# Extra tensor-engine matmuls before and after the attention-and-routing loop and at the start of the routed-expert phase

A Trainium2 kernel in raw Bass, reviewed for correctness before it was run.

## The reference

~~~python
import numpy as np
import jax
import jax.numpy as jnp
def _softmax(x, axis=-1):
    return jax.nn.softmax(x, axis=axis)
def _gelu(x):
    return jax.nn.gelu(x, approximate=True)
def _silu(x):
    return jax.nn.silu(x)
def _sigmoid(x):
    return jax.nn.sigmoid(x)
def _layernorm(x, axis=-1, eps=1e-05):
    m = jnp.mean(x, axis=axis, keepdims=True)
    v = jnp.var(x, axis=axis, keepdims=True)
    return (x - m) / jnp.sqrt(v + eps)
def _scatter_add(tgt, idx, src, axis=0):
    return tgt.at[idx].add(src)
def _segment_sum(src, seg, n):
    return jax.ops.segment_sum(src, seg, n)
kernel_name = 'mk_vit_tower_d2_tok_img512_r4_8483b6'
def setup_inputs(seed: int=0):
    np.random.seed(seed)
    _w = jnp.asarray
    def _rec_inputs():
        import jax
        import jax.numpy as jnp
        _rk = jax.random.key(seed)
        x = -0.000356955 + 1 * jax.random.normal(jax.random.fold_in(_rk, 1), (64, 3, 224, 224), jnp.float32)
        return x
    x = _rec_inputs()
    def _L0_tok_setup():
        import jax, jax.numpy as jnp
        import numpy as np
        key = jax.random.key(seed)
        k1, k2, k3 = jax.random.split(key, 3)
        B, C, H, W = (128, 3, 224, 224)
        E, p = (128, 16)
        K = C * p * p
        img = jax.random.normal(k1, (B, C, H, W), dtype=jnp.float32)
        w = jax.random.normal(k2, (E, K), dtype=jnp.float32) * (1.0 / np.sqrt(K))
        b = jax.random.normal(k3, (E,), dtype=jnp.float32)
        return {'img': img, 'w': w, 'b': b, 'patch_size': p}
    _L0_tok_all = _L0_tok_setup()
    _L0_tok_in = {k: v for k, v in _L0_tok_all.items() if k in ('w', 'b')}
    del _L0_tok_all
    def _L0_attn_setup():
        import jax, jax.numpy as jnp
        import numpy as np
        EPS = 1e-05
        def _act_quant(x):
            scale = 127.0 / jnp.clip(jnp.max(jnp.abs(x), axis=-1, keepdims=True), EPS)
            return jnp.clip(jnp.round(x * scale), -128.0, 127.0) / scale
        def _weight_quant(w):
            scale = 1.0 / jnp.clip(jnp.mean(jnp.abs(w)), EPS)
            return jnp.clip(jnp.round(w * scale), -1.0, 1.0) / scale
        def _bitlinear(x, w):
            xq = x + jax.lax.stop_gradient(_act_quant(x) - x)
            wq = w + jax.lax.stop_gradient(_weight_quant(w) - w)
            return jnp.einsum('bsd,od->bso', xq, wq)
        key = jax.random.key(seed)
        k1, k2, k3, k4 = jax.random.split(key, 4)
        B, S, D = (8, 512, 128)
        x = jax.random.normal(k1, (B, S, D), dtype=jnp.float32)
        s = (1.0 / D) ** 0.5
        Wq = jax.random.normal(k2, (D, D), dtype=jnp.float32) * s
        Wk = jax.random.normal(k3, (D, D), dtype=jnp.float32) * s
        Wv = jax.random.normal(k4, (D, D), dtype=jnp.float32) * s
        return {'x': x, 'Wq': Wq, 'Wk': Wk, 'Wv': Wv}
    _L0_attn_all = _L0_attn_setup()
    _L0_attn_in = {k: v for k, v in _L0_attn_all.items() if k in ('Wq', 'Wk', 'Wv')}
    del _L0_attn_all
    def _L0_ffn_setup():
        import jax, jax.numpy as jnp
        import numpy as np
        B, T, D = (4, 2048, 128)
        E, F, CAP = (8, 512, 1024)
        key = jax.random.key(seed)
        ks = jax.random.split(key, 6)
        s = 0.02
        return {'x': jax.random.normal(ks[0], (B, T, D), dtype=jnp.float32), 'Wr': jax.random.normal(ks[1], (D, E), dtype=jnp.float32) * s, 'W1': jax.random.normal(ks[2], (E, D, F), dtype=jnp.float32) * s, 'b1': jax.random.normal(ks[3], (E, F), dtype=jnp.float32) * s, 'W2': jax.random.normal(ks[4], (E, F, D), dtype=jnp.float32) * s, 'b2': jax.random.normal(ks[5], (E, D), dtype=jnp.float32) * s}
    _L0_ffn_all = _L0_ffn_setup()
    _L0_ffn_in = {k: v for k, v in _L0_ffn_all.items() if k in ('Wr', 'W1', 'b1', 'W2', 'b2')}
    del _L0_ffn_all
    def _L1_attn_setup():
        import jax, jax.numpy as jnp
        import numpy as np
        EMB = 128
        HEADS = 8
        HEAD_DIM = EMB // HEADS
        LN_EPS = 1e-05
        def _layernorm(v, gamma, beta):
            mu = jnp.mean(v, axis=-1, keepdims=True)
            var = jnp.var(v, axis=-1, keepdims=True)
            return (v - mu) * jax.lax.rsqrt(var + LN_EPS) * gamma + beta
        key = jax.random.key(seed)
        ks = jax.random.split(key, 7)
        b, t, e = (2, 768, EMB)
        x = jax.random.normal(ks[0], (b, t, e), dtype=jnp.float32)
        scale = 0.02
        Wq = jax.random.normal(ks[1], (e, e), dtype=jnp.float32) * scale
        Wk = jax.random.normal(ks[2], (e, e), dtype=jnp.float32) * scale
        Wv = jax.random.normal(ks[3], (e, e), dtype=jnp.float32) * scale
        Wo = jax.random.normal(ks[4], (e, e), dtype=jnp.float32) * scale
        bo = jnp.zeros((e,), dtype=jnp.float32)
        q_gamma = jnp.ones((HEAD_DIM,), dtype=jnp.float32)
        q_beta = jnp.zeros((HEAD_DIM,), dtype=jnp.float32)
        k_gamma = jnp.ones((HEAD_DIM,), dtype=jnp.float32)
        k_beta = jnp.zeros((HEAD_DIM,), dtype=jnp.float32)
        return {'x': x, 'Wq': Wq, 'Wk': Wk, 'Wv': Wv, 'Wo': Wo, 'bo': bo, 'q_gamma': q_gamma, 'q_beta': q_beta, 'k_gamma': k_gamma, 'k_beta': k_beta}
    _L1_attn_all = _L1_attn_setup()
    _L1_attn_in = {k: v for k, v in _L1_attn_all.items() if k in ('Wq', 'Wk', 'Wv', 'Wo', 'bo', 'q_gamma', 'q_beta', 'k_gamma', 'k_beta')}
    del _L1_attn_all
    def _L1_ffn_setup():
        import jax, jax.numpy as jnp
        import numpy as np
        H = 128
        FF = 4 * H
        E = 8
        K = 2
        B, S = (4, 1024)
        key = jax.random.key(seed)
        ks = jax.random.split(key, 4)
        s = 0.02
        return {'x': jax.random.normal(ks[0], (B, S, H), dtype=jnp.float32), 'Wg': jax.random.normal(ks[1], (H, E), dtype=jnp.float32) * s, 'bg': jnp.zeros((E,), dtype=jnp.float32), 'W1': jax.random.normal(ks[2], (E, H, FF), dtype=jnp.float32) * s, 'b1': jnp.zeros((E, FF), dtype=jnp.float32), 'W2': jax.random.normal(ks[3], (E, FF, H), dtype=jnp.float32) * s, 'b2': jnp.zeros((E, H), dtype=jnp.float32)}
    _L1_ffn_all = _L1_ffn_setup()
    _L1_ffn_in = {k: v for k, v in _L1_ffn_all.items() if k in ('Wg', 'bg', 'W1', 'b1', 'W2', 'b2')}
    del _L1_ffn_all
    return {'x': x, 'L0_tok_w': _L0_tok_in['w'], 'L0_tok_b': _L0_tok_in['b'], 'L0_attn_Wq': _L0_attn_in['Wq'], 'L0_attn_Wk': _L0_attn_in['Wk'], 'L0_attn_Wv': _L0_attn_in['Wv'], 'L0_ffn_Wr': _L0_ffn_in['Wr'], 'L0_ffn_W1': _L0_ffn_in['W1'], 'L0_ffn_b1': _L0_ffn_in['b1'], 'L0_ffn_W2': _L0_ffn_in['W2'], 'L0_ffn_b2': _L0_ffn_in['b2'], 'L1_attn_Wq': _L1_attn_in['Wq'], 'L1_attn_Wk': _L1_attn_in['Wk'], 'L1_attn_Wv': _L1_attn_in['Wv'], 'L1_attn_Wo': _L1_attn_in['Wo'], 'L1_attn_bo': _L1_attn_in['bo'], 'L1_attn_q_gamma': _L1_attn_in['q_gamma'], 'L1_attn_q_beta': _L1_attn_in['q_beta'], 'L1_attn_k_gamma': _L1_attn_in['k_gamma'], 'L1_attn_k_beta': _L1_attn_in['k_beta'], 'L1_ffn_Wg': _L1_ffn_in['Wg'], 'L1_ffn_bg': _L1_ffn_in['bg'], 'L1_ffn_W1': _L1_ffn_in['W1'], 'L1_ffn_b1': _L1_ffn_in['b1'], 'L1_ffn_W2': _L1_ffn_in['W2'], 'L1_ffn_b2': _L1_ffn_in['b2']}
def reference(x, L0_tok_w, L0_tok_b, L0_attn_Wq, L0_attn_Wk, L0_attn_Wv, L0_ffn_Wr, L0_ffn_W1, L0_ffn_b1, L0_ffn_W2, L0_ffn_b2, L1_attn_Wq, L1_attn_Wk, L1_attn_Wv, L1_attn_Wo, L1_attn_bo, L1_attn_q_gamma, L1_attn_q_beta, L1_attn_k_gamma, L1_attn_k_beta, L1_ffn_Wg, L1_ffn_bg, L1_ffn_W1, L1_ffn_b1, L1_ffn_W2, L1_ffn_b2):
    import jax
    import jax.numpy as jnp
    def _L0_tok_ref(img, w, b, patch_size):
        import jax, jax.numpy as jnp
        import numpy as np
        B, C, H, W = img.shape
        p = patch_size
        Hp, Wp = (H // p, W // p)
        S = Hp * Wp
        patches = img.reshape(B, C, Hp, p, Wp, p)
        patches = patches.transpose(0, 2, 4, 1, 3, 5).reshape(B, S, C * p * p)
        out = jnp.einsum('bsk,ek->bse', patches, w) + b
        return out
    def _L0_attn_ref(x, Wq, Wk, Wv):
        import jax, jax.numpy as jnp
        import numpy as np
        EPS = 1e-05
        def _act_quant(x):
            scale = 127.0 / jnp.clip(jnp.max(jnp.abs(x), axis=-1, keepdims=True), EPS)
            return jnp.clip(jnp.round(x * scale), -128.0, 127.0) / scale
        def _weight_quant(w):
            scale = 1.0 / jnp.clip(jnp.mean(jnp.abs(w)), EPS)
            return jnp.clip(jnp.round(w * scale), -1.0, 1.0) / scale
        def _bitlinear(x, w):
            xq = x + jax.lax.stop_gradient(_act_quant(x) - x)
            wq = w + jax.lax.stop_gradient(_weight_quant(w) - w)
            return jnp.einsum('bsd,od->bso', xq, wq)
        B, S, D = x.shape
        q = _bitlinear(x, Wq)
        k = _bitlinear(x, Wk)
        v = _bitlinear(x, Wv)
        scores = jnp.einsum('bqd,bkd->bqk', q, k) * B ** (-0.5)
        causal = jnp.tril(jnp.ones((S, S), dtype=bool))
        scores = jnp.where(causal, scores, -jnp.inf)
        attn = jax.nn.softmax(scores, axis=-1)
        return jnp.einsum('bqk,bkd->bqd', attn, v)
    def _L0_ffn_ref(x, Wr, W1, b1, W2, b2):
        import jax, jax.numpy as jnp
        import numpy as np
        B, T, D = (4, 2048, 128)
        E, F, CAP = (8, 512, 1024)
        Bb, Tt, Dd = x.shape
        N = Bb * Tt
        C = min(CAP, N)
        x_flat = x.reshape(N, Dd)
        logits = x_flat @ Wr
        probs = jax.nn.softmax(logits, axis=0)
        vals, idx = jax.lax.top_k(probs.T, C)
        selected = x_flat[idx]
        h = jax.nn.gelu(jnp.einsum('ecd,edf->ecf', selected, W1) + b1[:, None, :], approximate=False)
        out_e = jnp.einsum('ecf,efd->ecd', h, W2) + b2[:, None, :]
        weighted = vals[..., None] * out_e
        output = jnp.zeros_like(x_flat).at[idx.reshape(-1)].add(weighted.reshape(-1, Dd))
        return output.reshape(Bb, Tt, Dd)
    def _L1_attn_ref(x, Wq, Wk, Wv, Wo, bo, q_gamma, q_beta, k_gamma, k_beta):
        import jax, jax.numpy as jnp
        import numpy as np
        EMB = 128
        HEADS = 8
        HEAD_DIM = EMB // HEADS
        LN_EPS = 1e-05
        def _layernorm(v, gamma, beta):
            mu = jnp.mean(v, axis=-1, keepdims=True)
            var = jnp.var(v, axis=-1, keepdims=True)
            return (v - mu) * jax.lax.rsqrt(var + LN_EPS) * gamma + beta
        b, t, e = x.shape
        h, s = (HEADS, HEAD_DIM)
        q = (x @ Wq.T).reshape(b, t, h, s)
        k = (x @ Wk.T).reshape(b, t, h, s)
        v = (x @ Wv.T).reshape(b, t, h, s)
        q = _layernorm(q, q_gamma, q_beta)
        k = _layernorm(k, k_gamma, k_beta)
        scale = 1.0 / jnp.sqrt(jnp.float32(s))
        scores = jnp.einsum('bqhs,bkhs->bhqk', q, k) * scale
        rows = jnp.arange(t)[:, None]
        cols = jnp.arange(t)[None, :]
        scores = jnp.where(cols > rows, -jnp.inf, scores)
        attn = jax.nn.softmax(scores, axis=-1)
        out = jnp.einsum('bhqk,bkhs->bqhs', attn, v).reshape(b, t, e)
        return out @ Wo.T + bo
    def _L1_ffn_ref(x, Wg, bg, W1, b1, W2, b2):
        import jax, jax.numpy as jnp
        import numpy as np
        H = 128
        FF = 4 * H
        E = 8
        K = 2
        B, S = (4, 1024)
        logits = x @ Wg + bg
        w, idx = jax.lax.top_k(logits, K)
        w = jax.nn.softmax(w, axis=-1)
        h = jax.nn.silu(jnp.einsum('bsh,ehf->ebsf', x, W1) + b1[:, None, None, :])
        y = jnp.einsum('ebsf,efh->ebsh', h, W2) + b2[:, None, None, :]
        comb = jnp.einsum('bske,bsk->ebs', jax.nn.one_hot(idx, E, dtype=x.dtype), w)
        return jnp.einsum('ebsh,ebs->bsh', y, comb)
    h = _L0_tok_ref(x, L0_tok_w, L0_tok_b, 16)
    h = h + _L0_attn_ref(_layernorm(h, axis=-1), L0_attn_Wq, L0_attn_Wk, L0_attn_Wv)
    h = h + _L0_ffn_ref(_layernorm(h, axis=-1), L0_ffn_Wr, L0_ffn_W1, L0_ffn_b1, L0_ffn_W2, L0_ffn_b2)
    h = h + _L1_attn_ref(_layernorm(h, axis=-1), L1_attn_Wq, L1_attn_Wk, L1_attn_Wv, L1_attn_Wo, L1_attn_bo, L1_attn_q_gamma, L1_attn_q_beta, L1_attn_k_gamma, L1_attn_k_beta)
    h = h + _L1_ffn_ref(_layernorm(h, axis=-1), L1_ffn_Wg, L1_ffn_bg, L1_ffn_W1, L1_ffn_b1, L1_ffn_W2, L1_ffn_b2)
    return h
_drawn_inputs = setup_inputs
def setup_inputs(seed=0):
    import zlib
    import numpy as np
    out = dict(_drawn_inputs(seed))
    spreads = {'L1_attn_bo': (0.0, 0.47),
     'L1_attn_q_gamma': (1.0, 0.6),
     'L1_attn_q_beta': (0.0, 2.0),
     'L1_attn_k_gamma': (1.0, 0.6),
     'L1_attn_k_beta': (0.0, 2.0),
     'L1_ffn_bg': (0.0, 0.467),
     'L1_ffn_b1': (0.0, 2.0),
     'L1_ffn_b2': (0.0, 0.636)}
    factors = {'L0_ffn_Wr': 64.0,
     'L0_ffn_W1': 64.0,
     'L0_ffn_b1': 64.0,
     'L0_ffn_W2': 64.0,
     'L0_ffn_b2': 200.0,
     'L1_attn_Wq': 200.0,
     'L1_attn_Wk': 200.0,
     'L1_attn_Wv': 7.03,
     'L1_attn_Wo': 7.244,
     'L1_ffn_W1': 7.579}
    for name, (base, spread) in spreads.items():
        noise = np.random.default_rng([zlib.crc32(name.encode()), seed]).standard_normal(out[name].shape)
        drawn = base * np.exp(spread * noise) if base else spread * noise
        out[name] = jnp.asarray(drawn.astype(out[name].dtype))
    for name, factor in factors.items():
        out[name] = (out[name] * factor).astype(out[name].dtype)
    return out
~~~

## The kernel before

This version passed the check below.

Parts that the change does not touch are left out, as marked.

~~~python
from contextlib import ExitStack
import concourse.bass as bass
from concourse import mybir
ALU = mybir.AluOpType
ACT = mybir.ActivationFunctionType
F32 = mybir.dt.float32
BF16 = mybir.dt.bfloat16
X = mybir.AxisListType.X
IMAGES, CHANNELS, SIDE, PATCH = 64, 3, 224, 16
GRID = SIDE // PATCH
TOKENS = GRID * GRID
TILE = TOKENS // 2
D = 128
EXPERTS, FF = 8, 512
CHUNKS = FF // 128
ALL = IMAGES * TOKENS
UNITS = IMAGES // 2
TPU = 4
COLS = TPU * TILE
TILES = UNITS * TPU
LN_EPS = 1e-5
QUANT_EPS = 1e-5
ROUND = 12582912.0
NEG = -1e30
CAUSAL = TILE + 2 * TILE
PASSED = {}
# ... lines 27 to 42 left out
class ExpertWeights:
    def __init__(self, sb, sem, w1, w2, b2):
        self.w1, self.w2, self.b2 = w1, w2, b2
        self.w1e = sb("w1_all", [128, EXPERTS, FF])
        self.w2e = sb("w2_all", [128, EXPERTS, CHUNKS, D])
        self.b2e = sb("b2_all", [128, EXPERTS, D])
        self.sem = sem("w_all_in")
    def load(self, sp, e):
        sp.dma_start(self.w1e[:, e, :], self.w1[e]).then_inc(self.sem, 16)
        sp.dma_start(self.w2e[:, e], self.w2[e].rearrange("(f p) d -> p f d", p=128)).then_inc(self.sem, 16)
        sp.dma_start(self.b2e[:, e, :], self.b2[e:e + 1].to_broadcast([128, D])).then_inc(self.sem, 16)
# ... lines 54 to 88 left out
def build(nc, x, L0_tok_w, L0_tok_b, L0_attn_Wq, L0_attn_Wk, L0_attn_Wv, L0_ffn_Wr, L0_ffn_W1, L0_ffn_b1,
# ... lines 90 to 92 left out
    with ExitStack() as ctx:
        def sb(name, shape, dt=F32, where=ctx):
            return where.enter_context(nc.sbuf_tensor(name, shape, dt))
        def ps(name, shape, dt=F32, where=ctx):
            return where.enter_context(nc.psum_tensor(name, shape, dt))
        def sem(name):
            return ctx.enter_context(nc.semaphore(name))
# ... lines 100 to 106 left out
        logits_dram = nc.dram_tensor("logits_scratch", [EXPERTS, ALL], F32, kind="Internal").ap()
        hd_dram = nc.dram_tensor("h_scratch", [ALL, D], F32, kind="Internal").ap()
        xn_dram = nc.dram_tensor("xn_scratch", [ALL, D], F32, kind="Internal").ap()
        rows_dram = nc.dram_tensor("rows_scratch", [EXPERTS * REGION + 512, ROW], F32, kind="Internal").ap()
# ... lines 111 to 133 left out
        chosen = topk_experts(nc, sb, ps, sem, early, wr_all, L0_ffn_W1, b1n_topk, L0_ffn_W2, L0_ffn_b2, hd_dram,
                     ident, ones, logits_dram, xn_dram)
        expert_w = ExpertWeights(sb, sem, L1_ffn_W1, L1_ffn_W2, L1_ffn_b2)
        second = attend_and_route(nc, sb, ps, sem, early, attn_w, wg_sb, bo_b, bg_b, gains, hd_dram, acc_dram, rows_dram,
                         ident, ident_b, ones, mask_qk, halfpow, made, groups, expert_w)
        routed = routed_experts(nc, sb, ps, sem, early, b1n_routed, expert_w, acc_dram, rows_dram, ident, groups)
        def stages(eng, i):
            chosen[i](eng)
# ... lines 142 to 163 left out
def embed_and_attend(nc, sb, ps, sem, early, made, groups, x, w_tok, b_tok, wq, wk, wv, wr, hd_dram, ident, ident_b, ones,
                     mask_qk, halfpow, logits_dram, xn_dram):
    with ExitStack() as ph:
        S = lambda name, shape, dt=F32: sb(name, shape, dt, ph)
        P = lambda name, shape, dt=F32: ps(name, shape, dt, ph)
# ... lines 169 to 171 left out
        pix = S("pix", [2 * rows, 2, half, COLS])
        w_nat = S("w_nat", [D, CHANNELS * PATCH * PATCH])
        w_sel = S("w_sel", [D, half, 2 * rows])
        w_pix = S("w_pix", [2 * rows, half, D])
# ... lines 176 to 212 left out
        LG_ROWS = 32 * (TPU - 1) + EXPERTS
# ... lines 214 to 234 left out
        def load_weights(sp):
            sp.dma_start(w_nat[:], w_tok).then_inc(w_loaded, 16)
            sp.dma_start(bias[:], b_tok.rearrange("(e o) -> e o", o=1)).then_inc(w_loaded, 16)
            for i, w in enumerate((wq, wk, wv)):
                sp.dma_start(w3[:, i, :], w).then_inc(w_loaded, 16)
            sp.dma_start(wr_sb[:], wr).then_inc(w_loaded, 16)
        with nc.Block() as block:
# ... lines 242 to 258 left out
            def _(dve):
                st = Steps(dve, w_prep, 20, 0)
                dve.wait_ge(w_loaded, 16 * n_loads)
                wv5 = w_nat[:].rearrange("e (c p s j) -> e c s j p", c=CHANNELS, s=2, j=half)
                for s in range(2):
                    for c in range(CHANNELS):
# ... lines 265 to 299 left out
        LN_STEPS = 22
# ... lines 301 to 325 left out
        DEPTH, UNROLL = 4, 4
# ... lines 327 to 352 left out
        def emit_pe(pe):
# ... lines 354 to 370 left out
            def emit(n, k):
# ... lines 372 to 410 left out
                if live(n, 2, UNITS):
# ... lines 412 to 414 left out
                    for m in range(2):
                        q0, q1 = (slice((2 * m + i) * TILE, (2 * m + i + 1) * TILE) for i in range(2))
                        keys = slice(2 * m * TILE, (2 * m + 2) * TILE)
                        U, V = uT[:, (k - 2) % 2, :], xdT[:, (k - 2) % 2, :]
# ... lines 419 to 428 left out
                if live(n, 3, UNITS):
# ... lines 430 to 433 left out
                    for m in range(2):
                        T = probsT[:, (k - 3) % 2, m, :]
# ... lines 436 to 656 left out
def topk_experts(nc, sb, ps, sem, early, wr_all, w1, b1n, w2, b2, hd_dram, ident, ones, logits_dram,
                 xn_dram):
    CAP = 1024
    PER = 128 // EXPERTS
    RUN = ALL // PER
    BLK = 112
    BLOCKS = ALL // BLK
    BPP = RUN // BLK
    ST = CAP // 128
    NT = EXPERTS * ST
    U16, U32 = mybir.dt.uint16, mybir.dt.uint32
    HIGH = [65536.0 * 3 ** j for j in reversed(range(9))]
    LOW = [1.0 * 3 ** j for j in reversed(range(11))]
    STEPS = HIGH + LOW
    G = 512
    GT = G // 128
    PG = CAP // G
    GROUPS = EXPERTS * PG
    FC = FF // 128
    AHEAD = 6
    FIRST = AHEAD // PG
    RINGX, RINGY = 8, 4
    with ExitStack() as ph:
        S = lambda name, shape, dt=F32: sb(name, shape, dt, ph)
        P = lambda name, shape, dt=F32: ps(name, shape, dt, ph)
# ... lines 682 to 718 left out
        tokf = S("tokf", [128, NT])
        w1e = S("w1e", [128, 2, FF])
        w2e = S("w2e", [128, 2, FC, D])
        b1T = S("b1T", [128, EXPERTS * FC])
# ... lines 723 to 732 left out
        p_x, p_y, p_l = P("p_x", [128, G]), P("p_y", [128, GT, D]), P("p_l", [128, 512])
        p_up = [P(f"p_up{i}", [128, G]) for i in range(2)]
        lg_in, tc, v = sem("lg_or_rec_in"), sem("topk_const"), sem("topk_dve")
        pe_s, act_s = sem("topk_pe"), sem("topk_act")
# ... lines 737 to 747 left out
        V_ROW, V_SHIFTS, V_MAXIMA, V_SUMS, V_EQUAL, V_TAIL, V_RECS = 3, 4, 5, 6, 8, 13, 18
# ... lines 749 to 752 left out
        def topk_sp(sp):
            def weights(e):
                s = e % 2
                wait(sp, down, (e - 1) * PG)
                wait(sp, ybs, (e - 1) * PG)
                sp.dma_start(w1e[:, s, :], w1[e:e + 1].rearrange("e k f -> k (e f)")).then_inc(w_in[s], 16)
                sp.dma_start(w2e[:, s], w2[e:e + 1].rearrange("e (f p) d -> p (e f) d", p=128)
                             ).then_inc(w_in[s], 16)
# ... lines 761 to 822 left out
        def topk_pe(pe):
# ... lines 824 to 829 left out
            pe.wait_ge(tc, 10)
            pe.matmul(p_up[0][:, 0:2], ones[0:1, :], offs[:, 0:2], start=True, stop=False)
            pe.wait_ge(act_s, 1)
            pe.wait_ge(v, V_MAXIMA)
# ... lines 834 to 837 left out
            for i in range(len(STEPS)):
                pe.wait_ge(tallied, 2 * (i + 1))
                pe.matmul(p_up[i % 2][:, 0:2], same[:], cnt[:], start=False, stop=True).then_inc(summed, 1)
                if i + 1 < len(STEPS):
                    pe.matmul(p_up[(i + 1) % 2][:, 0:2], ones[0:1, :], offs[:, 0:2], start=True, stop=False)
                if i == 3:
                    pe.wait_ge(v, V_SUMS)
# ... lines 845 to 881 left out
            def upper(n, f):
# ... lines 883 to 885 left out
                wait(pe, act_h, n * FC + f - 1)
                pe.matmul(p_up[f % 2][:], w1e[:, s, f * 128:(f + 1) * 128], xgT[:, n % 2, :],
                          start=True, stop=True).then_inc(up, 1)
            def lower(n, t):
# ... lines 890 to 916 left out
        def topk_act(act):
# ... lines 918 to 943 left out
            for n in range(GROUPS + 3):
# ... lines 945 to 948 left out
                for f in range(FC):
                    if live(n, 1, GROUPS):
# ... lines 951 to 954 left out
                        c = (u // PG) * FC + f
                        act.activation(hT[:, u % 2, f, :], p_up[f % 2][:], ACT.Gelu, bias=b1T[:, c:c + 1]
                                       ).then_inc(act_h, 1)
                    if f == 1 and n < GROUPS:
# ... lines 959 to 964 left out
        def topk_dve(dve):
# ... lines 966 to 988 left out
            for i, step in enumerate(STEPS):
# ... lines 990 to 1005 left out
                dve.wait_ge(summed, i + 1)
                dve.tensor_scalar(enough[:], p_up[i % 2][:, 0:2], 0.0, None, ALU.is_ge, ALU.add,
                                  accum_out=passed[:]).then_inc(narrowed, 1)
                dve.wait_ge(narrowed, 3 * (i + 1) + (i > len(HIGH) - 1))
# ... lines 1010 to 1080 left out
HEADS = 8
HD = D // HEADS
AUX = 24
REGION = ALL + 512
ROW = D + 2
# ... lines 1086 to 1092 left out
RSQRT_MAGIC = float(0x5F3759DF)
NEWTON = 3
INVERSE_ROOT_STEPS = 3 + 3 * NEWTON
# ... lines 1096 to 1104 left out
class AttentionConstants:
    MADE = 8 + 4 + 3
# ... lines 1107 to 1119 left out
    VALS = 4
# ... lines 1121 to 1165 left out
class Groups:
    G = 512
    SIZE = G // 2
    GT = SIZE // 128
    MOST = -(-(-(-2 * ALL // SIZE) + EXPERTS - 1) // 2) * 2
    PER_EXPERT = -(-ALL // SIZE)
    TABLES = 20
    def __init__(self, sb, sem, fill, acc_dram, rows_dram):
        SIZE, GT, MOST, PER_EXPERT = self.SIZE, self.GT, self.MOST, self.PER_EXPERT
# ... lines 1175 to 1198 left out
    def constants(self, pool):
        SIZE, GT, MOST, PER_EXPERT = self.SIZE, self.GT, self.MOST, self.PER_EXPERT
# ... lines 1201 to 1212 left out
    def tables(self, dve):
        SIZE, GT, MOST, PER_EXPERT = self.SIZE, self.GT, self.MOST, self.PER_EXPERT
# ... lines 1215 to 1230 left out
        st.then(dve.tensor_reduce(self.gr[:], self.passed[:], X, ALU.add))
        st.then(dve.scalar_tensor_tensor(self.gr[:], self.gnum[:], float(SIZE), self.gr[:], ALU.mult, ALU.add))
        st.then(dve.tensor_tensor(self.gr[:], self.gr[:], self.behind[:], ALU.min))
        st.mark(dve.tensor_copy(self.row_tab[:], self.gr[:]))
        st.mark(dve.memset(self.again[:, 0:1], 0.0))
        st.then(dve.tensor_tensor(self.again[:, 1:], self.ge[:, 1:], self.ge[:, 0:MOST - 1], ALU.is_equal))
        st.then(dve.scalar_tensor_tensor(self.landed_f[:, 1:MOST + 1], self.again[:], -16.0 * GT,
                                         self.landed_f[:, 1:MOST + 1], ALU.mult, ALU.add))
        st.mark(dve.tensor_copy(self.landed_tab[:], self.landed_f[:, 1:MOST + 1]))
        st.then(dve.tensor_scalar(self.ge[:], self.ge[:], float(EXPERTS - 1), None, ALU.min))
        st.mark(dve.tensor_copy(self.expert_tab[:], self.ge[:]))
        assert st.k == self.TABLES, st.k
    def wait(self, eng):
        eng.wait_ge(self.tabs, self.TABLES)
        eng.wait_ge(self.padded, 16 * (EXPERTS + 1))
    def pad_behind(self, sp):
        G = self.G
        sp.wait_ge(self.cst, 8)
        sp.dma_start(self.rows_dram[EXPERTS * REGION:EXPERTS * REGION + G, :].rearrange("(t p) c -> p t c", p=128),
                     self.pad[:]).then_inc(self.padded, 16)
    def pad_output(self, pool):
        for i in range(2 * self.GT):
            pool.dma_start(self.acc_dram[ALL + i * 128:ALL + (i + 1) * 128, :], self.pad[:, i, 0:D]
                           ).then_inc(self.added[i % 2], 16)
    def pad_regions(self, eng, experts):
        GT, SIZE = self.GT, self.SIZE
        eng.wait_ge(self.tabs, 1)
        for e in experts:
            at = eng.value_load(self.fill_tab[0:1, e:e + 1], min_val=e * REGION, max_val=e * REGION + ALL)
            eng.dma_start(self.rows_dram[bass.ds(at, SIZE), :].rearrange("(t p) c -> p t c", p=128),
                          self.pad[:, 0:GT, :]).then_inc(self.padded, 16)
def attend_and_route(nc, sb, ps, sem, early, w_nat, wg_sb, bo_b, bg_b, gains, hd_dram, acc_dram, rows_dram,
                     ident, ident_b, ones, mask_qk, halfpow, made, groups, expert_w):
    with ExitStack() as ph:
        S = lambda name, shape, dt=F32: sb(name, shape, dt, ph)
        P = lambda name, shape, dt=F32: ps(name, shape, dt, ph)
        U32 = mybir.dt.uint32
        center, head_of, tri, ones_b, lower_e = made.center, made.head_of, made.tri, made.ones_b, made.lower_e
        aux_l, aux_r, vals, token, base = made.aux_l, made.aux_r, made.vals, made.token, made.base
        PAIR = 2 * TILE
        BANKS = 6
        LIVE = 2
        STRIP = 32
        ORDER = (0, 2, 1, 3)
        ROWS = 3
        wqkvT = S("wqkvT", [D, 3 * D])
        woT = S("woT", [D, D])
        h3 = S("h3", [TILE, 2, TPU, D])
        h3b = S("h3b", [TILE, 2, TPU, D])
        h3o = S("h3o", [TILE, 2, TPU, D])
        stats = S("a_stats", [TILE, TPU, 6])
        mv = S("a_mv", [TILE, 2, TPU, 2])
        vare = S("a_vare", [TILE, 2, TPU])
        rstd = S("a_rstd", [TILE, 2, TPU])
        xn = S("a_xn", [TILE, 2, TPU, D])
        xnT = S("a_xnT", [D, 2, COLS])
        qk = S("qk", [TILE, 2, TPU, 2 * D])
        sq = S("sq", [TILE, 2, TPU, 2 * D])
        var_h = S("var_h", [TILE, TPU * 2 * HEADS])
        var_e = S("var_e", [TILE, TPU * 2 * HEADS])
        root_t = S("root_t", [TILE, TPU * 2 * HEADS])
        rstd_h = S("rstd_h", [TILE, TPU * 2 * HEADS])
        qkn = S("qkn", [TILE, 2, TPU, 2 * D])
        q_var = S("q_var", [D, 4, LIVE, COLS])
        kT = S("kT", [D, 4, COLS])
        q_high, k_high = q_var[:].bitcast(BF16), kT[:].bitcast(BF16)
        var_of = S("var_of", [D, LIVE])
        wg_c = S("wg_centered", [D, EXPERTS])
        gains_var = S("gains_var", [D, LIVE, 2])
        negmax = S("a_negmax", [TILE, 2, TPU, HEADS], BF16)
        probsT = S("a_probsT", [TILE, 2, 2 * BANKS, 2 * PAIR])
        oT = S("oT", [D, 2, 2, PAIR])
        rsum = S("a_rsum", [TILE, 2, 2 * HEADS])
        o_n = S("o_n", [TILE, 2, TPU, D])
        o2T = S("o2T", [D, 2, COLS])
        h4 = S("h4", [TILE, 2, TPU, D])
        stats4 = S("stats4", [TILE, TPU, 6])
        mv4 = S("mv4", [TILE, 2, TPU, 2])
        vare4 = S("vare4", [TILE, 2, TPU])
        rstd4 = S("rstd4", [TILE, 2, TPU])
        minus4 = S("minus_mean4", [TILE, TPU])
        shift4 = S("shift4", [TILE, 2, TPU])
        row = S("routed_row", [TILE, ROWS, 2, TPU, ROW])
        h4T = S("h4T", [D, 2, COLS])
        lgs = S("lgs", [TILE, TPU, EXPERTS])
        oh = S("oh", [TILE, 2, TPU, EXPERTS])
        oh_b = S("oh_b", [TILE, TPU, EXPERTS], BF16)
        tmp8 = S("tmp8", [TILE, TPU, EXPERTS])
        best = S("best", [TILE, 2, TPU])
# ... lines 1320 to 1326 left out
        slot_f = S("slot_f", [TILE, 2, TPU])
        slot_u = S("slot_u", [TILE, ROWS, 2, TPU], U32)
        p_tr = P("a_p_tr", [128, 512])
        p_q = [P(f"a_p_q{i}", [128, 512]) for i in range(2)]
        p_max = [P(f"a_p_max{i}", [TILE, 512]) for i in range(2)]
        p_sc = [P(f"a_p_sc{i}", [TILE, 512]) for i in range(2)]
        p_av = P("a_p_av", [128, 512])
        p_trb = p_tr[:].bitcast(BF16)
        wmm, wcp = sem("a_w_mm"), sem("a_w_copied")
        N = {}
# ... lines 1337 to 1367 left out
        TOP_ONE_HOT = 14
        e2_ready = sem("e2_ready")
        prefixed = sem("prefixed")
        scattered = [sem(f"scattered{i}") for i in range(ROWS)]
        STAGES, DEPTH = 9, 8
        def dma_done(eng, sems, u, k, per=1):
# ... lines 1374 to 1378 left out
        def scatter_done(eng, u):
            if u >= 0:
                eng.wait_ge(scattered[u % ROWS], (u // ROWS + 1) * 16 * 2 * TPU)
        hd_view = hd_dram.rearrange("(t p) d -> p t d", p=TILE)
        acc_view = acc_dram[0:ALL, :].rearrange("(t p) d -> p t d", p=TILE)
        def sp_emit(sp):
            def emit(n, k):
# ... lines 1386 to 1388 left out
                if 2 <= n < 6:
                    for e in (2 * n - 4, 2 * n - 3):
                        expert_w.load(sp, e)
                if live(n, 4, UNITS):
                    u = n - 4
# ... lines 1394 to 1402 left out
        def pe_emit(pe):
            def turn(dst, src):
                return pe.transpose(dst, src, ident[0:src.shape[0], 0:src.shape[0]])
            def emit(n, k):
# ... lines 1407 to 1414 left out
                def max_products(i, u):
# ... lines 1416 to 1431 left out
                    for k, both in enumerate(zip(*spans)):
                        for p, (rows, v, q0, k0, size, c) in enumerate(both):
                            pe.matmul(p_max[p][:, c:c + size], high(q_high, rows, s4, v, (q0, TILE)),
                                      high(k_high, rows, s4, (k0, size)), start=(c == 0), stop=False,
                                      skip_group_check=True)
                        if 2 * k + 2 == len(spans[0]):
                            yield
                def max_masks(i):
                    for p in range(2):
                        m = places(i + p)[0]
                        if m is None:
                            pe.matmul(p_max[p][:, 0:4 * TILE], ident_b[0:TILE, 0:TILE],
                                      mask_qk[:].unsqueeze(1).to_broadcast([TILE, 4, TILE]),
                                      start=False, stop=True, skip_group_check=True).then_inc(maxmm, 1)
                        else:
                            pe.matmul(p_max[p][:, 0:2 * PAIR].rearrange("p (h c) -> p h c", h=2)[:, :, TILE:PAIR],
                                      ident_b[0:TILE, 0:TILE],
                                      mask_qk[:].unsqueeze(1).to_broadcast([TILE, 2, TILE]),
# ... lines 1450 to 1493 left out
                def qkv_tile(t):
# ... lines 1495 to 1501 left out
                    else:
                        done(pe, qkv_act, 4, u, t - 1)
                    pe.matmul(p_q[t % 2][0:TILE, 0:3 * D], xnT[:, u % 2, t * TILE:(t + 1) * TILE], wqkvT[:],
                              start=True, stop=True).then_inc(qkv, 1)
                def keep_fast(t):
# ... lines 1507 to 1518 left out
                    else:
                        done(pe, maxed, 12, UNITS - 1)
                        bank = p_max[t % 2]
                    pe.matmul(bank[0:TILE, 0:3 * D], xnT[:, (UNITS - 1) % 2, 0:TILE], wqkvT[:], start=True, stop=True)
                def weigh(m, g):
                    if not on[5]:
# ... lines 1525 to 1649 left out
                    end = 64 + (TPU + 1) * EXPERTS
                    pe.matmul(p_q[1][0:TILE, 64:64 + TPU * EXPERTS], tri[:], oh_b[:].rearrange("p t e -> p (t e)"),
                              start=True, stop=False, skip_group_check=True)
                    for b in range(TPU):
                        last = pe.matmul(p_q[1][0:TILE, 64 + (b + 1) * EXPERTS:end].rearrange("p (t e) -> p t e", e=EXPERTS),
                                         ones_b[:], oh_b[:, b:b + 1, :].to_broadcast([TILE, TPU - b, EXPERTS]),
                                         start=False, stop=(b == TPU - 1), skip_group_check=True)
                    last.then_inc(prefixed, 1)
                scores_and_max(6, 5, 8, 4)
                turn_xn()
                wo()
                turn_q_and_k()
                scores_and_max(8, 5, 10, 4)
                weigh(0, 0)
                qkv_tile(0)
                keep_fast(0)
                weigh(0, 1)
                qkv_tile(1)
                keep_fast(1)
                turn_m()
                scores_and_max(10, 5, 0, 3)
                qkv_tile(2)
                keep_fast(2)
                qkv_tile(3)
                keep_fast(3)
                turn_o(0)
                scores_and_max(0, 4, 2, 3)
                weigh(1, 0)
                turn_h4()
                prefix()
                weigh(1, 1)
                scores_and_max(2, 4, 4, 3)
                turn_o(1)
                gate()
                scores_and_max(4, 4, 6, 3)
                turn_o_n()
            early.wait(pe)
            pe.wait_ge(made.cfix, made.MADE)
            pe.matmul(p_tr[:, 0:D], w_nat[:, 0, :], center[:], start=True, stop=True)
            pe.matmul(p_tr[:, D:2 * D], w_nat[:, 1, :], center[:], start=True, stop=True)
            pe.transpose(p_tr[:, 2 * D:3 * D], w_nat[:, 2, :], ident[:])
            pe.matmul(p_av[:, 0:EXPERTS], ones[:], wg_sb[:], start=True, stop=True)
            pe.transpose(p_tr[:, 3 * D:4 * D], w_nat[:, 3, :], ident[:]).then_inc(wmm, 1)
            pe.wait_ge(wcp, 8)
            straight(pe, emit, DEPTH, UNITS)
        def act_emit(act):
            def emit(n, k):
                on = [live(n, i, UNITS) for i in range(STAGES)]
                def exps(lo, hi, skew):
                    if not on[skew]:
                        return
                    u = n - skew
                    for i in range(lo, hi):
                        if i == 0:
                            done(act, av, 2, u - 2)
                        done(act, scored, 12, u, i + 1)
                        act.activation(probsT[:, u % 2, i, :], p_sc[i % 2][:, 0:2 * PAIR], ACT.Exp).then_inc(exped, 1)
                def tile(t):
                    if not on[2]:
                        return
                    u = n - 2
                    done(act, qkv, 4, u, t + 1)
                    if t == 0:
                        done(act, qk_normed, 1, u - 2)
                        done(act, av, 2, u - 4)
                        done(act, head_var, 1, u - 2)
                    act.copy(qk[:, u % 2, t, :], p_q[t % 2][0:TILE, 0:2 * D])
                    act.activation(sq[:, u % 2, t, :], p_q[t % 2][0:TILE, 0:2 * D], ACT.Square)
                    act.copy(vals[:, u % 4, t, :, 0:HD],
                             p_q[t % 2][0:TILE, 2 * D:3 * D].rearrange("p (h s) -> p h s", h=HEADS)
                             ).then_inc(qkv_act, 1)
                def copy_oT(m):
                    if not on[5]:
                        return
                    u = n - 5
                    done(act, av, 2, u, m + 1)
                    if m == 0:
                        done(act, o_turned, 2, u - 1)
                    act.copy(oT[:, m].rearrange("p g c -> p (g c)"), p_av[:, 0:2 * PAIR]).then_inc(oT_ready, 1)
                if on[6]:
                    u = n - 6
                    done(act, o2_turned, 1, u)
                    act.copy(o2T[:, u % 2, :], p_tr[:, 0:COLS]).then_inc(o2T_ready, 1)
                exps(6, 8, 5)
                if on[2]:
                    u = n - 2
                    done(act, xn_turned, 1, u)
                    done(act, qkv, 4, u - 2)
                    act.copy(xnT[:, u % 2, :], p_tr[:, 0:COLS]).then_inc(xnT_ready, 1)
                if on[3]:
                    u = n - 3
# ... lines 1741 to 1756 left out
                if on[6]:
                    u = n - 6
                    done(act, rstd4_r, 4, u)
                    scatter_done(act, u - ROWS)
                    for t in range(TPU):
                        last = act.activation(row[:, u % ROWS, 0, t, 0:D], h4[:, u % 2, t, :], ACT.Identity,
                                              bias=shift4[:, u % 2, t:t + 1], scale=rstd4[:, u % 2, t:t + 1])
                    last.then_inc(row_ready, 1)
# ... lines 1765 to 1775 left out
                if on[6]:
                    u = n - 6
                    done(act, row_ready, 2, u, 1)
                    act.copy(row[:, u % ROWS, 1, :, 0:D], row[:, u % ROWS, 0, :, 0:D]).then_inc(row_ready, 1)
                exps(4, 6, 4)
            early.wait(act)
# ... lines 1782 to 1786 left out
        def dve_emit(dve):
            def emit(n, k):
                on = [live(n, i, UNITS) for i in range(STAGES)]
                def maxes(lo, hi, skew):
# ... lines 1791 to 1793 left out
                    for i in range(lo, hi):
# ... lines 1795 to 1798 left out
                        h = slice(2 * ORDER[at], 2 * ORDER[at] + 2)
                        src = p_max[i % 2][:, 0:4 * TILE]
                        if group == 1:
                            dve.tensor_reduce(negmax[:, u % 2, 0::2, h], src.rearrange("p (m h c) -> p m h c", m=2, h=2),
# ... lines 1803 to 1928 left out
                if on[7]:
                    u = n - 7
                    scatter_done(dve, u - ROWS)
                    done(dve, e2_ready, 1, u)
                    s_st.mark(dve.tensor_scalar(w12[:, 0, :], e2[:], 1.0, None, ALU.add))
# ... lines 1934 to 1941 left out
                if on[7]:
                    u = n - 7
                    dve.wait_ge(slotted, s_st.base + 4)
                    s_st.mark(dve.tensor_copy(row[:, u % ROWS, 0, :, D + 1], w12[:, 1, :]))
                    s_st.mark(dve.tensor_tensor(row[:, u % ROWS, 1, :, D + 1], w12[:, 1, :], e2[:], ALU.mult))
                newton(1)
                if on[7]:
                    u = n - 7
                    dve.tensor_copy(row[:, u % ROWS, 0, :, D], token[:])
                    dve.tensor_copy(row[:, u % ROWS, 1, :, D], token[:])
                newton(1)
                maxes(4, 6, 3)
# ... lines 1954 to 1958 left out
                if on[7]:
                    u = n - 7
                    s_st.mark(dve.tensor_scalar(token[:], token[:], float(COLS), None, ALU.add))
                    dve.wait_ge(slotted, s_st.base + 8)
                    s_st.mark(dve.tensor_copy(slot_u[:, u % ROWS], slot_f[:]))
                    assert s_st.k == N["slotted"], s_st.k
                newton(1)
# ... lines 1966 to 1994 left out
            dve.scalar_tensor_tensor(wg_c[:], p_av[:, 0:EXPERTS], -1.0 / D, wg_sb[:], ALU.mult, ALU.add
                                     ).then_inc(wcp, 1)
            dve.tensor_copy(wqkvT[:], p_tr[:, 0:3 * D]).then_inc(wcp, 1)
            dve.tensor_copy(woT[:], p_tr[:, 3 * D:4 * D]).then_inc(wcp, 1)
            straight(dve, emit, DEPTH, UNITS)
            groups.tables(dve)
        def pool_emit(pool):
# ... lines 2002 to 2006 left out
            def emit(n, k):
                on = [live(n, i, UNITS) for i in range(STAGES)]
                def scatter(places, skew):
# ... lines 2010 to 2012 left out
                    for i in places:
# ... lines 2014 to 2019 left out
                        pool.indirect_dma_start(
                            rows_dram, bass.IndirectOffsetOnAxis(ap=slot_u[:, u % ROWS, c, t:t + 1], axis=0),
                            row[:, u % ROWS, c, t, :], None).then_inc(scattered[u % ROWS], 16)
                if on[3]:
                    u = n - 3
# ... lines 2025 to 2052 left out
        def all_routed(eng):
            for s in h4_stored:
                eng.wait_ge(s, 16 * UNITS // 2)
            for i, s in enumerate(scattered):
                eng.wait_ge(s, 16 * 2 * TPU * len(range(i, UNITS, ROWS)))
            groups.wait(eng)
        return sp_emit, pe_emit, act_emit, dve_emit, pool_emit, all_routed
def routed_experts(nc, sb, ps, sem, early, b1n, expert_w, acc_dram, rows_dram, ident, groups):
    G, GT, MOST = groups.SIZE, groups.GT, groups.MOST
    expert_tab, row_tab, landed_tab = groups.expert_tab, groups.row_tab, groups.landed_tab
    FC = FF // 128
    U32 = mybir.dt.uint32
    assert MOST % 2 == 0
    with ExitStack() as ph:
        S = lambda name, shape, dt=F32: sb(name, shape, dt, ph)
        P = lambda name, shape, dt=F32: ps(name, shape, dt, ph)
        w1e = S("r_w1e", [128, 2, FF])
        w2e, b2e = expert_w.w2e, expert_w.b2e
        b1T = S("r_b1T", [128, EXPERTS * FC])
        idx = S("r_idx", [128, 4, GT], U32)
# ... lines 2073 to 2079 left out
        p_y = [P(f"r_p_y{i}", [128, 512 // D, D]) for i in range(2)]
        p_up = [P(f"r_p_up{i}", [128, 512]) for i in range(FC)]
        w1_taken = sem("r_w1_taken")
        b1_turned, b1_ready = sem("r_b1_turned"), sem("r_b1_ready")
# ... lines 2084 to 2087 left out
        DEPTH, UNROLL = 3, 4
        def finish(eng, s, per, u, at=None, apart=False):
            done(eng, s, per, u, at, MOST, apart)
        def dma_done(eng, sems, u, k, per):
            if isinstance(u, int):
                if u >= 0:
                    eng.wait_ge(sems[k % 2], (min(u, MOST - 2 + k % 2) // 2 + 2) * 16 * per)
            else:
                eng.wait_ge(sems[k % 2], (u - k % 2 + 4) * (8 * per))
        def rows_in(eng, u, k):
            if isinstance(u, int):
                eng.wait_ge(x_in[k % 4], (u // 4 + 1) * 16)
            else:
                eng.wait_ge(x_in[k % 4], (u - k % 4 + 4) * 4)
        def routed_sp(sp):
            def emit(n, k):
                if live(n, 0, MOST):
                    s = k % 4
                    r = sp.value_load(row_tab[0:1, span(n, 1)], min_val=0, max_val=EXPERTS * REGION + G)
                    finish(sp, turned, 1, n - 4)
                    finish(sp, split, 1, n - 4)
                    sp.dma_start(xg[:, s], rows_dram[bass.ds(r, G), :].rearrange("(t p) c -> p t c", p=128)
                                 ).then_inc(x_in[s], 16)
            software_pipeline(sp, emit, DEPTH, UNROLL, MOST)
        def routed_pool(pool):
            def emit(n, k):
                if live(n, 3, MOST):
                    u = n - 3
                    if isinstance(u, int) and u == 0:
                        for a in added:
                            pool.wait_ge(a, 16 * GT)
                    dma_done(pool, added, u - 2, (k - 5) % 2, GT)
                    if not isinstance(u, int) or u > 0:
                        most = 8 * GT * (MOST + 2)
                        at = pool.value_load(landed_tab[0:1, span(u, 1)], min_val=16 * GT, max_val=most)
                        wait(pool, added[(k - 4) % 2], at, apart=True)
                    finish(pool, ywr, 1, u, apart=True)
                    for t in range(GT):
                        pool.indirect_dma_start(acc_dram,
                                                bass.IndirectOffsetOnAxis(ap=idx[:, (k - 3) % 4, t:t + 1], axis=0),
                                                yw[:, (k - 3) % 4, t, :], None, compute_op=ALU.add
                                                ).then_inc(added[(k - 3) % 2], 16)
            software_pipeline(pool, emit, DEPTH, UNROLL, MOST)
            for a in added:
                pool.wait_ge(a, 16 * GT * (MOST // 2 + 1))
        def routed_pe(pe):
            early.wait(pe)
            pe.transpose(p_y[0][:, 0, 0:EXPERTS * FC], b1n[:], ident[0:EXPERTS * FC, 0:EXPERTS * FC]
                         ).then_inc(b1_turned, 1)
            pe.wait_ge(b1_ready, 1)
            expert_w.wait(pe)
            def emit(n, k):
                if live(n, 2, MOST):
                    e = pe.value_load(expert_tab[0:1, span(n - 2, 1)], min_val=0, max_val=EXPERTS - 1)
                def lower(t):
                    if not live(n, 2, MOST):
                        return
                    u = n - 2
                    if t == 0:
                        finish(pe, act_h, FC, u)
                        finish(pe, ybs, 1, u - 2)
                    for f in range(FC):
                        last = pe.matmul(p_y[k % 2][:, t, :], hT[:, (k - 2) % 2, f, t * 128:(t + 1) * 128],
                                         w2e[:, bass.ds(e, 1), f, :], start=(f == 0), stop=(f == FC - 1))
                    if t == GT - 1:
                        last.then_inc(down, 1)
                for f in range(FC):
                    if live(n, 1, MOST):
                        u = n - 1
                        if f == 0:
                            finish(pe, w1_taken, 1, u)
                            finish(pe, xgT_ready, 1, u)
                        finish(pe, act_h, FC, u - 1, f + 1)
                        pe.matmul(p_up[f][:, 0:G], w1e[:, (k - 1) % 2, f * 128:(f + 1) * 128],
                                  xgT[:, (k - 1) % 2, :], start=True, stop=True).then_inc(up, 1)
                    if f % 2:
                        lower(f // 2)
                    if f == 1 and live(n, 0, MOST):
                        rows_in(pe, n, k)
                        finish(pe, xgT_ready, 1, n - 1)
                        for t in range(GT):
                            last = pe.transpose(p_x[:, t * 128:(t + 1) * 128], xg[:, k % 4, t, 0:D], ident[:])
                        last.then_inc(turned, 1)
            software_pipeline(pe, emit, DEPTH, UNROLL, MOST)
        def routed_act(act):
            act.wait_ge(b1_turned, 1)
            act.copy(b1T[:], p_y[0][:, 0, 0:EXPERTS * FC]).then_inc(b1_ready, 1)
            act.wait_ge(b1_ready, 1)
            def emit(n, k):
                if live(n, 1, MOST):
                    u = n - 1
                    e = act.value_load(expert_tab[0:1, span(u, 1)], min_val=0, max_val=EXPERTS - 1)
                    finish(act, down, 1, u - 2)
                for f in range(FC):
                    if live(n, 1, MOST):
                        finish(act, up, FC, u, f + 1, apart=True)
                        act.activation(hT[:, (k - 1) % 2, f, :], p_up[f][:, 0:G], ACT.Silu,
                                       bias=b1T[:, bass.ds(e * FC + f, 1)]).then_inc(act_h, 1)
                    if f == 1 and live(n, 0, MOST):
# ... lines 2187 to 2190 left out
        def routed_dve(dve):
            expert_w.wait(dve)
            def emit(n, k):
                if live(n, 0, MOST):
                    taken = dve.value_load(expert_tab[0:1, span(n, 1)], min_val=0, max_val=EXPERTS - 1)
                    finish(dve, up, FC, n - 2, apart=True)
                    dve.tensor_copy(w1e[:, k % 2, :], expert_w.w1e[:, bass.ds(taken, 1), :].rearrange("p e f -> p (e f)")
                                    ).then_inc(w1_taken, 1)
                if live(n, 2, MOST):
# ... lines 2200 to 2219 left out
_INS = ['x', 'L0_tok_w', 'L0_tok_b', 'L0_attn_Wq', 'L0_attn_Wk', 'L0_attn_Wv', 'L0_ffn_Wr', 'L0_ffn_W1',
# ... lines 2221 to 2223 left out
_OUTS = [((ALL + Groups.G, D), 'float32')]
def kernel(**inputs):
# ... lines 2226 to 2231 left out
    for name in _INS:
        a = _np.ascontiguousarray(inputs[name])
        arrays[f"in_{name}_dram"] = a
        args.append(nc.dram_tensor(f"in_{name}_dram", a.shape, _mybir.dt.from_np(a.dtype), kind="ExternalInput").ap())
    for i, (shape, dtype) in enumerate(_OUTS):
        dt = _mybir.dt.from_np(_np.dtype(dtype))
        args.append(nc.dram_tensor(f"out_{i}_dram", shape, dt, kind="ExternalOutput").ap())
# ... lines 2239 to 2243 left out
~~~

## The change

The tensor engine is clock-gated when it goes idle, so the change gives it throwaway matmuls wherever it would otherwise wait. Twelve run before the attention loop. After the loop, pairs are paced by the completions of the last unit's eight row scatters. Three more run at the start of the routed-expert phase, once the expert weights are resident. Their results land in PSUM banks that real groups later restart, so no output should change.

~~~diff
--- before.py
+++ after.py
@@ -1271,8 +1271,9 @@
         BANKS = 6
         LIVE = 2
         STRIP = 32
         ORDER = (0, 2, 1, 3)
+        FILL = 12
         ROWS = 3
         wqkvT = S("wqkvT", [D, 3 * D])
         woT = S("woT", [D, D])
         h3 = S("h3", [TILE, 2, TPU, D])
@@ -1690,9 +1691,16 @@
             pe.transpose(p_tr[:, 2 * D:3 * D], w_nat[:, 2, :], ident[:])
             pe.matmul(p_av[:, 0:EXPERTS], ones[:], wg_sb[:], start=True, stop=True)
             pe.transpose(p_tr[:, 3 * D:4 * D], w_nat[:, 3, :], ident[:]).then_inc(wmm, 1)
             pe.wait_ge(wcp, 8)
+            for i in range(FILL):
+                pe.matmul(p_max[i % 2][0:TILE, 0:3 * D], w_nat[:, 0, 0:TILE], wqkvT[:], start=True, stop=True)
             straight(pe, emit, DEPTH, UNITS)
+            last = (UNITS - 1) % ROWS
+            for i in range(2 * TPU):
+                pe.wait_ge(scattered[last], 16 * (2 * TPU * ((UNITS - 1) // ROWS) + i + 1))
+                for b in range(2):
+                    pe.matmul(p_max[b][0:TILE, 0:3 * D], xnT[:, (UNITS - 1) % 2, 0:TILE], wqkvT[:], start=True, stop=True)
         def act_emit(act):
             def emit(n, k):
                 on = [live(n, i, UNITS) for i in range(STAGES)]
                 def exps(lo, hi, skew):
@@ -2131,12 +2139,14 @@
             for a in added:
                 pool.wait_ge(a, 16 * GT * (MOST // 2 + 1))
         def routed_pe(pe):
             early.wait(pe)
+            expert_w.wait(pe)
+            for b in range(3):
+                pe.matmul(p_up[b][:, 0:512], expert_w.w1e[:, b, 0:128], expert_w.w1e[:, b, :], start=True, stop=True)
             pe.transpose(p_y[0][:, 0, 0:EXPERTS * FC], b1n[:], ident[0:EXPERTS * FC, 0:EXPERTS * FC]
                          ).then_inc(b1_turned, 1)
             pe.wait_ge(b1_ready, 1)
-            expert_w.wait(pe)
             def emit(n, k):
                 if live(n, 2, MOST):
                     e = pe.value_load(expert_tab[0:1, span(n - 2, 1)], min_val=0, max_val=EXPERTS - 1)
                 def lower(t):
~~~

## The check

The check is the build for the chip, then a run in the instruction-level simulator with its race detector on. The run must end, and the outputs must be finite and agree with the reference within bounds. The ways it can end:

A. it passes
B. a data race: two accesses to the same memory (SBUF, PSUM or DRAM) that nothing orders, a PSUM bank conflict among them
C. a semaphore race: a wait that different increments can meet, or an increment or clear that is not ordered with a wait and can change what the wait sees
D. deadlock or hang: instructions wait on each other for ever, whether the build finds the cycle, the simulator stops, or the run times out
E. NaN or inf turns up in an output or on the way
F. wrong values: finite, but they differ from the reference by more than the check allows
G. a read of memory that was never written or still holds another tile's data, or an access out of bounds
H. the build refuses the kernel: no space, an operand or instruction that the hardware rules do not allow, or a check of the builder such as low-precision accumulation
I. the chip stops the program with an error

## The review, before the run

**Fill before the loop.** `pe.wait_ge(wcp, 8)` precedes it, so DVE's copy into `wqkvT` has landed, and `w_nat` is covered by `early.wait(pe)`. The operands are [128, 98] and [128, 384], and the output is [98, 384] fp32, which fits one bank. The first real products in `p_max` use `start=(c == 0)`, which clears the bits again. All of this is on PE in program order. Safe.

**Fill in the routed phase.** `expert_w.wait(pe)` now comes before the reads of `expert_w.w1e`. Outputs are [128, 512], one bank each. The later real matmuls into `p_up[f]` have `start=True`, and ACT reads only after `up`, which the fillers do not increment. Moving the wait ahead of the transpose closes no cycle, because the weights are loaded by SP in the earlier phase. Safe, provided the phase gate covers the aliased banks.

**Fill after the loop: counts.** `UNITS = 32` and `ROWS = 3`, so `last = 31 % 3 = 1`. Units 1, 4, ..., 31 use `scattered[1]`. That is 11 units of 8 scatters, or 11 * 8 * 16 = 1408. The waits run over 16 * (80 + i + 1) = 1296, 1312, ..., 1408. The last equals the total, so nothing hangs.

**Fill after the loop: what the waits mean.** This is the place that deserves the least trust. The eight indirect DMAs of unit 31 all do `.then_inc(scattered[u % ROWS], 16)`. Nothing shown makes one wait for another's completion before it is issued. The waits for 1296 to 1392 therefore fall inside a set of increments in flight together.

The Trainium skill's "DMA: Bandwidth & Descriptors" page says a DMA issued from GpSimd, as these are, posts its sixteen increments from engines that finish independently. It also says that two DMAs in flight on one semaphore can satisfy a wait for the first with increments of the second. So 1296 can be met by any scatter of the eight, or by a mixture of them.

Every other visible wait on this family is for a full unit. `scatter_done` asks for `(u // ROWS + 1) * 16 * 2 * TPU`, and the ring of three semaphores keeps the next unit from adding before that. `x_in`, `added` and `h4_stored` are split over slots in the same way. The new loop is the first to wait inside a unit. The data does not depend on which scatter landed, but a race detector that checks semaphores would object to the wait itself.

**Fill after the loop: data.** The `p_max` writes come after DVE's last maxima, because the scatters depend on `slot_u`, which DVE writes later. `xnT` slot 1 gets no further ACT write.

The end is less clear. The last pair of matmuls starts after 1408 and increments nothing. `all_routed` lets the other engines go at that same count. `r_w1e` is the first allocation of the routed phase and `wqkvT` the first of this one, so they probably share an address. DVE's first `tensor_copy(w1e[:, k % 2, :], ...)` waits for no PE event when `n = 0`. Unless the omitted `stages` code has a real barrier, that write is unordered with PE's read of `wqkvT`. This hazard comes later in time than the ambiguous waits.

**Other points.** The filler results are never read, so wrong values are unlikely. The inputs are finite and written. `last` in `pe_emit` does not disturb the local `last` inside the nested functions. The operand forms match those of `keep_fast` and `qkv_tile`, so a build refusal is unlikely.

Chances: A 0.22, B 0.24, C 0.48, D 0.02, E 0.01, F 0.01, G 0.01, H 0.01, I 0.00.

Forecast: C.

## The result

The version failed with a semaphore race.

~~~text
SemaphoreRace: PE (I-14911) waits for semaphore $239 scattered1 >= 1296, which can be met by Pool (I-26969) (incremented it to 1296) and also by Pool (I-26991) (incremented it to 1408): on hardware the wait may pass after either.
~~~

## The repair

A later version passed the same check. Against the failing version:

~~~diff
--- before.py
+++ after.py
@@ -1689,23 +1689,23 @@
             pe.matmul(p_tr[:, 0:D], w_nat[:, 0, :], center[:], start=True, stop=True)
             pe.matmul(p_tr[:, D:2 * D], w_nat[:, 1, :], center[:], start=True, stop=True)
             pe.transpose(p_tr[:, 2 * D:3 * D], w_nat[:, 2, :], ident[:])
             pe.matmul(p_av[:, 0:EXPERTS], ones[:], wg_sb[:], start=True, stop=True)
             pe.transpose(p_tr[:, 3 * D:4 * D], w_nat[:, 3, :], ident[:]).then_inc(wmm, 1)
             pe.wait_ge(wcp, 8)
             for i in range(FILL):
                 pe.matmul(p_max[i % 2][0:TILE, 0:3 * D], w_nat[:, 0, 0:TILE], wqkvT[:], start=True, stop=True)
             straight(pe, emit, DEPTH, UNITS)
-            last = (UNITS - 1) % ROWS
-            for i in range(2 * TPU):
-                pe.wait_ge(scattered[last], 16 * (2 * TPU * ((UNITS - 1) // ROWS) + i + 1))
-                for b in range(2):
-                    pe.matmul(p_max[b][0:TILE, 0:3 * D], xnT[:, (UNITS - 1) % 2, 0:TILE], wqkvT[:], start=True, stop=True)
+            scatter_done(pe, UNITS - 2)
+            expert_w.wait(pe)
+            for i in range(FILL):
+                pe.matmul(p_max[i % 2][0:TILE, 0:3 * D], expert_w.w1e[:, 0, 0:TILE], expert_w.w1e[:, 1, 0:3 * D],
+                          start=True, stop=True)
         def act_emit(act):
             def emit(n, k):
                 on = [live(n, i, UNITS) for i in range(STAGES)]
                 def exps(lo, hi, skew):
                     if not on[skew]:
                         return
                     u = n - skew
                     for i in range(lo, hi):
                         if i == 0:
~~~

## Why

**The lines.** The fault is the wait in the loop after `straight(pe, emit, DEPTH, UNITS)`:

`pe.wait_ge(scattered[last], 16 * (2 * TPU * ((UNITS - 1) // ROWS) + i + 1))`

With `UNITS = 32`, `ROWS = 3` and `TPU = 4`, `last` is 31 % 3 = 1. The eight waits are for 1296, 1312, and so on up to 1408.

**The increments.** Each unit issues eight scatters, one per `c` and `t`, each ending in `.then_inc(scattered[u % ROWS], 16)`. Units 1, 4, ..., 28 are ten units and bring `scattered1` to 10 * 8 * 16 = 1280. The writers of `row` call `scatter_done(act, u - ROWS)` and `scatter_done(dve, u - ROWS)`. For unit 31 these wait for (28 // 3 + 1) * 128 = 1280, so all earlier units on `scattered1` are counted before unit 31 scatters.

Unit 31 then adds 8 * 16 = 128, up to 1408. Counted in issue order, its first scatter takes the semaphore to 1296 and its last to 1408.

**The message.** Those are the two values that the tool names. Nothing the checker found makes the last scatter finish after the first. If the last one finishes first, it takes the semaphore from 1280 to 1296 and PE passes. The wait for 1296 therefore does not mean one definite event.

The same arithmetic applies to 1312 through 1392, where any two to seven of the eight would do; the tool printed only the first. The wait for 1408 is sound, since it needs all 88 scatters on that semaphore.

**What the repair removes.** It deletes the loop and puts `scatter_done(pe, UNITS - 2)` in its place. That waits on `scattered[30 % 3]`, which is `scattered[0]`, for (30 // 3 + 1) * 128 = 1408. Units 0, 3, ..., 30 are eleven, so 1408 is that semaphore's full total and no subset of scatters can reach it.

This cures the ambiguity itself. It gives up pacing by single scatters and starts the filler once unit 30's rows have landed. A smaller repair would keep only the wait for 1408 (not run).

**What the repair adds besides.** `expert_w.wait(pe)` and the operands `expert_w.w1e[:, 0, 0:TILE]` and `expert_w.w1e[:, 1, 0:3 * D]` do not bear on the message. The wait belongs to the new operands, which SP loads by DMA. Those weights are allocated outside the phase, so the filler no longer reads `xnT` or `wqkvT`, whose space the next phase may reuse.

**What has nothing to do with it.** The twelve matmuls before `straight`, the three into `p_up[b]`, and the moved `expert_w.wait(pe)` in `routed_pe` are unchanged in the version that passed.

**What is not settled.** The failing version may also have held a data race between the last filler matmuls and the next phase's first writes over `wqkvT`. The tool reported only the semaphore, and the repair changed those operands in the same step. No run shows the wait repaired with the old operands kept.

## On a chip

The wait could really pass after any of the scatters: the Trainium skill's "DMA: Bandwidth & Descriptors" page says that DMAs in flight on one semaphore can fill each other's count. By the code this fault alone would shift only timing, because the matmuls behind the wait do not read the scattered rows and their results in `p_max` are not read. Whether the filler's operands were also exposed to the next phase's writes is not shown.

## The review in hindsight

The review was right in letter and in place. The deciding step was to ask what each count meant after finding that the counts themselves added up: "The waits for 1296 to 1392 therefore fall inside a set of increments in flight together." It then compared this with the other visible waits on the family, which all ask for a whole unit, and noted that the data did not depend on the order but that the wait itself would be refused. The tool named 1296 and 1408, the first and last values the review had worked out.

It gave "the ring of three semaphores" as what keeps the next unit from adding early, which holds for the unit that follows, since that unit adds to another semaphore. The unit three later, which adds to the same one, is held back by `scatter_done(act, u - ROWS)` and `scatter_done(dve, u - ROWS)`; this does not alter the conclusion.

Its second suspicion, the filler's reads of `wqkvT` against the next phase's first writes, was neither confirmed nor refuted. The repair moved the filler to other operands in the same step as the wait.

## What to carry to other kernels

When several DMAs that may be in flight together add to one semaphore, do not wait for a count that some of them can reach without the rest; such a count does not say which have finished. Check this whenever a new wait reuses an existing semaphore, even where the wait only paces throwaway work and the final count is right. If finer pacing is needed, give each DMA in flight its own semaphore, as the Trainium skill's "DMA: Bandwidth & Descriptors" page advises.
